# A change to a kernel

A Trainium2 kernel in Tile for eight cores. Each change is traced through the code before it is run; then its result is given, and at the end why.

## The inputs

From the reference program:

~~~python
kernel_name = 'mk_prb_d1_jaxref_r4_4adf6a'
~~~

The reference program's inputs, by name, type and shape, before any split over the cores:

~~~text
L0_attn_x: bfloat16 [1, 2048, 512]
L0_attn_x_q: bfloat16 [1, 1, 512]
L0_attn_x_k: bfloat16 [1, 1, 512]
L0_attn_x_v: bfloat16 [1, 1, 512]
L0_attn_Wq: bfloat16 [512, 512]
L0_attn_Wk: bfloat16 [512, 512]
L0_attn_Wv: bfloat16 [512, 512]
L0_attn_emb0: bfloat16 [1, 1, 512]
L0_attn_emb1: bfloat16 [1, 1, 512]
L0_ffn_Wr: bfloat16 [64, 512]
L0_ffn_router_bias: bfloat16 [64]
L0_ffn_affinity: bfloat16 [64, 4]
L0_ffn_te_W1: bfloat16 [256, 512]
L0_ffn_te_b1: bfloat16 [256]
L0_ffn_te_W2: bfloat16 [4, 256]
L0_ffn_te_b2: bfloat16 [4]
L0_ffn_Wg: bfloat16 [64, 512, 128]
L0_ffn_Wu: bfloat16 [64, 512, 128]
L0_ffn_Wd: bfloat16 [64, 128, 512]
L0_ffn_Sg: bfloat16 [2, 512, 512]
L0_ffn_Su: bfloat16 [2, 512, 512]
L0_ffn_Sd: bfloat16 [2, 512, 512]
~~~

## The kernel

This version passes the check below. Parts that the changes do not touch are left out, as marked.

~~~python
import numpy as np
import ml_dtypes
import concourse.bass as bass
from concourse import mybir
from concourse.kernels.custom_comms.mesh import (
    tile_mesh_allgather_device,
    tile_mesh_alltoall_device,
)
BF = mybir.dt.bfloat16
F32 = mybir.dt.float32
I32 = mybir.dt.int32
U32 = mybir.dt.uint32
ALU = mybir.AluOpType
ACTF = mybir.ActivationFunctionType
AX = mybir.AxisListType
ALL = [list(range(8))]
NT = 18
CAP = 288
NX = NT - 8
T = 2048
# ... lines 21 to 23 left out
def kernel(tc, ins, outs):
# ... lines 25 to 31 left out
    neg = np.where(p_[None, :] >= p_[:, None], 0.0, -30000.0)
    parts_b = [
        ("ident", np.eye(128)), ("ones", np.ones((128, 128))),
        ("ustr", (p_[:, None] < p_[None, :]).astype(np.float64)), ("neg", neg),
# ... lines 36 to 38 left out
    parts_f = [
        ("b1c", rows((e_ // 8) * 64 * 128 + (e_ % 8) * 128)), ("iotahi", rows((np.arange(8)[:, None] * 64 + np.arange(NT)[None, :]).reshape(-1))), ("dconst", rows((7 - e_ % 8) * 128)),
# ... lines 41 to 44 left out
    def build(parts, dt):
# ... lines 46 to 49 left out
        return off, np.concatenate([a for _, a in parts], 1).astype(dt)
# ... lines 51 to 54 left out
    before_d = nc.inline_tensor(np.repeat((np.arange(8)[None, :] < np.arange(8)[:, None]).astype(np.float64), 128, axis=1).astype(ml_dtypes.bfloat16), name="cst_before")
    own_d = nc.inline_tensor(np.concatenate([np.eye(8), np.eye(8, k=-1)], 1).astype(np.float32), name="cst_own")
    xn_own_d = nc.dram_tensor("xn_own_d", [256, 512], BF)
    ret_d = nc.dram_tensor("ret_d", [8 * CAP, 512], BF)
    xn_all_d = ret_d[0:T, :]
    rcv_d = nc.dram_tensor("rcv_d", [8 * CAP + 128, 512], BF)
    from contextlib import ExitStack
    with ExitStack() as st:
        cst = st.enter_context(tc.tile_pool(name="cst", bufs=1))
        wk = st.enter_context(tc.tile_pool(name="wk", bufs=2))
        ps = st.enter_context(tc.tile_pool(name="ps", bufs=1, space=bass.MemoryType.PSUM))
        def ps1(tag, shape, dt=F32):
            return ps.tile(list(shape), dt, tag=tag, bufs=2 if tag in "Sg" else 1, name="ps" + tag)
        def psS(shape=(128, 512), dt=F32):
            return ps1("S", shape, dt)
        turn = [0]
        def psR(shape=(128, 512), dt=F32):
            turn[0] += 1
            return ps1("Sg"[turn[0] % 2], shape, dt)
        ET = mybir.EngineType
        with tc.manual_schedule():
            def after(dma, ev):
                tc.add_manual_dep(getattr(dma, "ins", dma), getattr(ev, "ins", ev).name, mybir.DependencyInfo(mybir.DependencyClass.Sync, mybir.DependencyReason.DATA), reason="keep the DMA rings short")
            cbt = cst.tile(list(cb.shape), BF, name="cbt")
            cft = cst.tile(list(cf.shape), F32, name="cft")
            B = lambda n: cbt[:, offb[n][0]:offb[n][0] + offb[n][1]]
            C = lambda n: cft[:, offf[n][0]:offf[n][0] + offf[n][1]]
            xo = cst.tile([128, 2, 512], BF, name="xo")
# ... lines 83 to 95 left out
            nc.sync.dma_start(out=xo[:], in_=x[0].rearrange("(i p) d -> p i d", p=128))
            nc.scalar.dma_start(out=cbt[:], in_=cb_d[:, :])
            nc.sync.dma_start(out=Wr_n[:], in_=ins["L0_ffn_Wr"][:, :])
            nc.scalar.dma_start(out=te1_n[:], in_=ins["L0_ffn_te_W1"][:, :].rearrange("(o p) d -> p o d", p=128))
            nc.sync.dma_start(out=te2_n[:], in_=ins["L0_ffn_te_W2"][:, :])
            nc.scalar.dma_start(out=cft[:], in_=cf_d[:, :])
            for ci, c in enumerate("qkv"):
                nc.sync.dma_start(out=mix[:, ci, :], in_=ins["L0_attn_x_" + c][0, 0, :].rearrange("(k p) -> p k", p=128))
            nc.scalar.dma_start(out=b1[:], in_=ins["L0_ffn_te_b1"][:].rearrange("(o p) -> p o", p=128))
            nc.scalar.dma_start(out=b2[:], in_=ins["L0_ffn_te_b2"][:].partition_broadcast(128))
# ... lines 106 to 115 stand in the diff
            nc.gpsimd.memset(warm[:], 0.0)
            nc.scalar.activation(warm[:, 0:1], warm[:, 0:1], ACTF.Gelu)
            bs = cst.tile([128, 2, 6], F32, name="bs")
            mv = cst.tile([128, 2, 2], F32, name="mv")
            for i in range(2):
                nc.vector.bn_stats(bs[:, i, :], xo[:, i, :])
# ... lines 122 to 129 left out
            xn = cst.tile([128, 2, 512], BF, name="xn")
            for i in range(2):
                nc.vector.tensor_scalar(xn[:, i, :], xo[:, i, :], mv[:, i, 0:1], rs[:, i:i + 1], op0=ALU.subtract, op1=ALU.mult)
            xT = cst.tile([128, 4, 256], BF, name="xT")
            pt = ps1("t", [128, 4, 256], BF)
            for k in range(4):
                for i in range(2):
                    nc.tensor.transpose(pt[:, k, i * 128:(i + 1) * 128], xo[:, i, k * 128:(k + 1) * 128], identb)
            nc.scalar.copy(xT[:], pt[:])
            pw = ps1("o", [128, 4, 64], BF)
            for k in range(4):
                nc.tensor.transpose(pw[:, k, :], Wr_n[:, k * 128:(k + 1) * 128], identb[0:64, 0:64])
# ... lines 142 to 144 left out
            pt3 = psS((128, 4, 256), BF)
            for k in range(4):
                for o in range(2):
                    nc.tensor.transpose(pt3[:, k, o * 128:(o + 1) * 128], te1_n[:, o, k * 128:(k + 1) * 128], identb)
            nc.scalar.copy(te1T[:], pt3[:])
            pt4 = ps1("y", [128, 2, 4], BF)
            for o in range(2):
                nc.tensor.transpose(pt4[:, o, :], te2_n[:, o * 128:(o + 1) * 128], identb[0:4, 0:4])
            te2T = cst.tile([128, 2, 4], F32, name="te2T")
            nc.vector.tensor_copy(te2T[:], pt4[:])
            pm = ps1("y", [128, 8])
            for k in range(4):
                for i in range(2):
                    nc.tensor.matmul(pm[:, k:k + 1], xn[:, i, k * 128:(k + 1) * 128], B("ones")[:, 0:1], start=(i == 0), stop=(i == 1))
            for k in range(4):
                nc.tensor.matmul(pm[:, 4 + k:5 + k], xn[:, 1, k * 128:(k + 1) * 128], identb[:, 127:128], start=True, stop=True)
# ... lines 161 to 163 left out
            tile_mesh_allgather_device(tc, xma[:], xms[:], "R p k -> S p R k", replica_groups=ALL)
            nc.sync.dma_start(out=xn_own_d[:, :].rearrange("(i p) d -> p i d", p=128), in_=xn[:])
            after(load_wn("k"), ev_xms)
            nc.sync.dma_start(out=ownm[:], in_=own_d[bass.ds(pid, 1), :].partition_broadcast(128))
            nc.sync.dma_start(out=aff[:].rearrange("p e n -> p (e n)"), in_=ins["L0_ffn_affinity"][:, :].rearrange("e n -> (e n)").partition_broadcast(128))
            nc.sync.dma_start(out=bef[:], in_=before_d[bass.ds(pid, 1), :])
            emb = cst.tile([128, 2, 512], BF, name="emb")
            embh = cst.tile([128, 2, 64], BF, name="embh")
            for i in range(2):
                nc.sync.dma_start(out=emb[:, i, :], in_=ins[f"L0_attn_emb{i}"][0, 0, :].partition_broadcast(128))
                nc.sync.dma_start(out=embh[:, i, :], in_=ins[f"L0_attn_emb{i}"][0, 0, bass.ds(pid * 64, 64)].partition_broadcast(128))
            nc.sync.dma_start(out=rcv_d[8 * CAP:8 * CAP + 128, :], in_=zero[:])
            nc.sync.dma_start(out=ret_d[T:8 * CAP, :].rearrange("(n p) d -> p n d", p=128), in_=zero[:].unsqueeze(1).to_broadcast([128, 8 * CAP // 128 - 16, 512]))
            WgS = cst.tile([128, 2, 8, 4, 128], BF, name="WgS")
            WdS = cst.tile([128, 8, 512], BF, name="WdS")
# ... lines 179 to 181 left out
            def load_w(w, h):
                nmn = ("Wg", "Wu")[w]
                return nc.sync.dma_start(out=WgS[:, w, h * 4:h * 4 + 4].rearrange("p e k f -> p e (k f)"), in_=ins["L0_ffn_" + nmn][bass.ds(pid * 8 + h * 4, 4), :, :].rearrange("e (p k) f -> p e (k f)", k=4))
            def load_d(h):
                return nc.sync.dma_start(out=WdS[:, h * 4:h * 4 + 4], in_=ins["L0_ffn_Wd"][bass.ds(pid * 8 + h * 4, 4), :, :].rearrange("e f d -> f e d"))
            def load_s(tl, nmn, i):
                return nc.sync.dma_start(out=tl[:, i], in_=ins["L0_ffn_" + nmn][i].rearrange("(k p) d -> p k d", p=128))
            tile_mesh_allgather_device(tc, xn_all_d, xn_own_d[:, :], replica_groups=ALL)
            xnT = cst.tile([128, 4, 257], BF, name="xnT")
            pt2 = psR((128, 4, 256), BF)
            for k in range(4):
                for i in range(2):
                    nc.tensor.transpose(pt2[:, k, i * 128:(i + 1) * 128], xn[:, i, k * 128:(k + 1) * 128], identb)
            nc.scalar.copy(xnT[:, :, 1:257], pt2[:])
# ... lines 196 to 199 left out
            def mixin(ci):
                for k in range(4):
                    nc.scalar.activation(inT[:, ci, k, :], D[:, k, :], ACTF.Copy, scale=mixf[:, ci, k:k + 1])
            def mixadd(ci):
                nc.vector.tensor_add(inT[:, ci, :, :], inT[:, ci, :, :], xnT[:, :, 1:257])
            wT = {c: cst.tile([128, 4, 512], BF, name=f"wT{c}") for c in "qkv"}
            def wtrans(c):
                for h in range(2):
                    ptw = psR((128, 2, 512), BF)
                    for k in range(2):
                        for o in range(4):
                            nc.tensor.transpose(ptw[:, k, o * 128:(o + 1) * 128], wn[c][:, o, (2 * h + k) * 128:(2 * h + k + 1) * 128], identb)
                    nc.scalar.copy(wT[c][:, 2 * h:2 * h + 2, :], ptw[:])
            pr = ps1("o", [128, 3, 64])
            for k in range(4):
                nc.tensor.matmul(pr[:, 2, :], B("ones"), WrT[:, k, :], start=(k == 0), stop=(k == 3))
# ... lines 216 to 220 left out
            Lraw = cst.tile([128, 2, 64], F32, name="Lraw")
            nm = cst.tile([128, 2], F32, name="nm")
            nc.vector.tensor_scalar(nm[:], mv[:, :, 0], -1.0, None, op0=ALU.mult)
            for i in range(2):
                tmp = wk.tile([128, 64], F32, name="tmpl")
                nc.vector.scalar_tensor_tensor(tmp[:], cs[:], nm[:, i:i + 1], pr[:, i, :], op0=ALU.mult, op1=ALU.add)
                nc.vector.tensor_scalar(Lraw[:, i, :], tmp[:], rs[:, i:i + 1], None, op0=ALU.mult)
            LBr = cst.tile([128, 2, 64], F32, name="LBr")
            bc2 = lambda ap: ap.unsqueeze(1).to_broadcast([128, 2, 64])
            nc.vector.tensor_tensor(LBr[:], Lraw[:], bc2(rb[:]), op=ALU.add)
            wtrans("q")
            xmT = cst.tile([128, 4], F32, name="xmT")
            nc.vector.tensor_reduce(out=xmT[:], in_=xma[:, :, 0:4].rearrange("p r k -> p k r"), axis=AX.X, op=ALU.add)
# ... lines 234 to 238 left out
            with nc.allow_low_precision("one nonzero term"):
                nc.vector.tensor_reduce(out=xnT[:, :, 0], in_=prv[:], axis=AX.X, op=ALU.add)
            nc.vector.tensor_sub(D[:], xnT[:, :, 0:256], xnT[:, :, 1:257])
            ph = ps1("t", [128, 2])
# ... lines 243 to 247 left out
            for o in range(2):
                nc.scalar.activation(h1[:, o, :], ph[:, o:o + 1].to_broadcast([128, 128]), ACTF.Gelu, bias=b1[:, o:o + 1], scale=1.0 / T)
            pz = ps1("t", [128, 4])
            for o in range(2):
                nc.tensor.matmul(pz[:], h1[:, o, :], te2T[:, o, :], start=(o == 0), stop=(o == 1))
            nc.scalar.activation(warm[:, 1:2], warm[:, 1:2], ACTF.Exp)
# ... lines 254 to 256 left out
            nc.vector.tensor_reduce(out=zm[:, 0:1], in_=z[:], axis=AX.X, op=ALU.max, negate=True)
            nc.scalar.activation(z[:], z[:], ACTF.Exp, bias=zm[:, 0:1], accum_out=zm[:, 1:2])
# ... lines 259 to 261 left out
            nc.vector.reciprocal(zm[:, 2:3], zm[:, 1:2])
            nc.vector.tensor_scalar(z[:], z[:], zm[:, 2:3], 0.5, op0=ALU.mult, op1=ALU.mult)
            dom = cst.tile([128, 64], F32, name="dom")
            nc.vector.tensor_scalar(dom[:], aff[:, :, 0], z[:, 0:1], None, op0=ALU.mult)
            for n in range(1, 4):
                nc.vector.scalar_tensor_tensor(dom[:], aff[:, :, n], z[:, n:n + 1], dom[:], op0=ALU.mult, op1=ALU.add)
            mixadd(0)
# ... lines 269 to 283 stand in the diff
            rep = cst.tile([128, 2, 64], F32, name="rep")
            for i in range(2):
                nc.vector.max(v8[:, i, :], LB[:, i, :])
            nc.vector.memset(v8[:, :, 4:8], 3.0e38)
            for i in range(2):
                nc.vector.match_replace(out=rep[:, i, :], in_to_replace=v8[:, i, :], in_values=LB[:, i, :], imm_value=-3.0e38)
            M = cst.tile([128, 2, 64], BF, name="M")
            nc.vector.tensor_tensor(M[:], LB[:], rep[:], op=ALU.is_gt)
# ... lines 292 to 303 stand in the diff
            pb = ps1("t", [128, 2, 64])
            inc = cst.tile([128, 2, 64], BF, name="inc")
            Mf = M[:].rearrange("p i e -> p (i e)")
            incf = inc[:].rearrange("p i e -> p (i e)")
            nc.vector.tensor_tensor_scan(incf, B("rm64"), Mf, 0.0, op0=ALU.mult, op1=ALU.add)
            rk = cst.tile([128, 3, 64], F32, name="rk")
            nc.vector.tensor_copy(rk[:], pk[:])
            nc.vector.tensor_mul(incf, incf, Mf)
            for w in range(2):
                for r in range(8):
                    nc.tensor.matmul(pb[:, w, :], B("ones")[0:1, :] if w else bef[:, r * 128:(r + 1) * 128], cnt[:, r, :], start=(r == 0), stop=(r == 7))
            mixadd(1)
            qk(1, "k")
# ... lines 317 to 319 left out
            tile_mesh_alltoall_device(tc, A[:], qks[:], "R p S t -> S p R t", replica_groups=ALL)
            loc = cst.tile([128, 64], F32, name="loc")
            nc.vector.tensor_tensor_scan(loc[:], B("rm8"), rk[:, 0, :], 0.0, op0=ALU.mult, op1=ALU.add)
            nc.vector.tensor_sub(loc[:], loc[:], rk[:, 0, :])
            Qp = cst.tile([128, 2, 64], F32, name="Qp")
            nc.vector.tensor_tensor(Qp[:], rk[:, 1:3, :], bc2(loc[:]), op=ALU.add)
            nc.vector.tensor_scalar(Qp[:], Qp[:], 511.0, -256.0, op0=ALU.min, op1=ALU.add)
            def pick(dst, src):
                for i in range(2):
                    for j in range(4):
# ... lines 330 to 336 stand in the diff
            nc.vector.tensor_scalar(nti[:, 1, :], nti[:, 0, :], 7, None, op0=ALU.arith_shift_right)
            ntx = cst.tile([128, 64], F32, name="ntx")
            nc.vector.tensor_scalar(ntx[:], nti[:, 1, :], -1.0, 0.0, op0=ALU.add, op1=ALU.max)
            gr = cst.tile([128, 2, 64], F32, name="gr")
            nc.vector.tensor_tensor(gr[:], rk[:, 1:3, :], bc2(pb[:, 0, :]), op=ALU.add)
            Xi = cst.tile([128, 64], F32, name="Xi")
            nc.vector.tensor_tensor_scan(Xi[:], B("rm8"), ntx[:], 0.0, op0=ALU.mult, op1=ALU.add)
# ... lines 344 to 348 left out
            nc.vector.scalar_tensor_tensor(tt[:], gr[:], 128.0, bc2(dd[:]), op0=ALU.is_ge, op1=ALU.mult)
            nc.vector.tensor_tensor(gr[:], gr[:], bc2(C("b1c")), op=ALU.add)
# ... lines 351 to 353 left out
            pj = w8("pj")
            pick(pj, tt)
            pji = cst.tile([128, 5, 8], I32, name="pji")
# ... lines 357 to 361 left out
            hl = cst.tile([128, 4, 8], F32, name="hl")
            ev_hl = nc.vector.tensor_copy(hl[:], pji[:, 1:5, :])
            v1, ovq = w8("v1"), w8("ovq")
            v2 = hl[:, 3, :]
            nc.vector.tensor_scalar(ovq[:], hl[:, 2, :], CAP - 256.0, 1.0e6, op0=ALU.is_ge, op1=ALU.mult)
            nc.vector.tensor_scalar(v1[:], hl[:, 2, :], 0.0, -2.0, op0=ALU.is_ge, op1=ALU.mult)
            nc.vector.tensor_add(hl[:, 0, :], hl[:, 0, :], ovq[:])
            nc.vector.scalar_tensor_tensor(v1[:], v1[:], 1.0, C("tl1"), op0=ALU.add, op1=ALU.mult)
            hb = cst.tile([128, 4, 8], BF, name="hb")
# ... lines 371 to 376 stand in the diff
                for k in range(4):
                    nc.tensor.matmul(pv_[:], inT[:, 2, k, i * 128:(i + 1) * 128], wT["v"][:, k, :], start=(k == 0), stop=(k == 3))
                nc.scalar.activation(vs[:, i, :], pv_[:], ACTF.Tanh, scale=0.5)
            tile_mesh_alltoall_device(tc, va[:].rearrange("p (r i) f -> p r i f", i=2)[:, :, :, 0:64], vs[:], "R p i (S f) -> S p R i f", replica_groups=ALL)
            shg = cst.tile([128, 8, 256], BF, name="shg", tag="wTk")
            shu = cst.tile([128, 8, 2, 256], BF, name="shu")
            def shared_in(m):
                pg = psR((128, 2, 256))
                for w, tl in ((0, Sg), (1, Su)):
                    for k in range(4):
                        nc.tensor.matmul(pg[:, w, :], tl[:, m // 4, k, (m % 4) * 128:(m % 4 + 1) * 128], xnT[:, k, 1:257], start=(k == 0), stop=(k == 3))
                nc.scalar.activation(shg[:, m, :], pg[:, 0, :], ACTF.Tanh, scale=0.5)
                nc.scalar.copy(shu[:, m], pg[:])
            for m in range(4):
                shared_in(m)
# ... lines 392 to 396 left out
            hoh = cst.tile([128, 8, 8 * NT], BF, name="hoh", tag="bef")
            ptb = ps1("o", [128, 2, 8 * NT])
            b8 = lambda ap, n: ap.unsqueeze(2).to_broadcast([128, 8, n])
            nc.vector.tensor_tensor(oh0[:], B("iota128").unsqueeze(1).to_broadcast([128, 8, 128]), b8(hb[:, 1, :], 128), op=ALU.is_equal)
            nc.vector.tensor_tensor(oh[:, 0], oh0[:], b8(hb[:, 2, :], 128), op=ALU.mult)
            nc.vector.tensor_tensor(oh[:, 1], oh0[:], b8(hb[:, 3, :], 128), op=ALU.mult)
            for c in range(8):
                (nc.gpsimd if c in (1, 3, 5) else nc.vector).tensor_scalar(hoh[:, c, :], C("iotahi"), hl[:, 0, c:c + 1], None, op0=ALU.is_equal)
            for w in range(2):
                for c in range(8):
                    nc.tensor.matmul(ptb[:, w, :], oh[:, w, c, :], hoh[:, c, :], start=(c == 0), stop=(c == 7))
            tb = cst.tile([128, 8, 2, NT], BF, name="tb")
# ... lines 409 to 418 stand in the diff
            nc.vector.tensor_scalar(hold[:], Af, -TH, -0.5, op0=ALU.is_ge, op1=ALU.add)
            nc.vector.tensor_scalar(up[:], Af, TH, -0.5, op0=ALU.is_gt, op1=ALU.add)
            Xo = cst.tile([128, 8, 8], F32, name="Xo")
            nc.vector.tensor_tensor(Xo[:], Xi[:].rearrange("p (c e) -> p e c", c=8), ownm[:, 0:8].unsqueeze(1).to_broadcast([128, 8, 8]), op=ALU.mult)
            Xow = w8("Xow")
            nc.vector.tensor_reduce(out=Xow[:], in_=Xo[:], axis=AX.X, op=ALU.add)
# ... lines 425 to 427 left out
            nc.vector.tensor_reduce(out=tef[:], in_=tec[:], axis=AX.X, op=ALU.add)
            tei = cst.tile([128, NX], I32, name="tei")
            nc.vector.tensor_scalar(tei[:], tef[:], 7.0, None, op0=ALU.min)
            wn_ = lambda n, dt=F32: cst.tile([128, NT], dt, name=n)
            nz = cst.tile([128, 8, NT], F32, name="nz")
            ev_nz = nc.vector.scalar_tensor_tensor(nz[:], rt[:, :, 0, :], 0.0, C("src256").unsqueeze(2).to_broadcast([128, 8, NT]), op0=ALU.not_equal, op1=ALU.mult)
            so, s1, s2, ab = wn_("so"), wn_("s1"), wn_("s2"), wn_("ab")
            nc.vector.tensor_reduce(out=so[:], in_=nz[:].rearrange("p r n -> p n r"), axis=AX.X, op=ALU.add)
            nc.vector.tensor_reduce(out=s1[:], in_=rt[:, :, 0, :].rearrange("p r n -> p n r"), axis=AX.X, op=ALU.add)
            nc.vector.scalar_tensor_tensor(ab[:], s1[:], -1.0, s1[:], op0=ALU.mult, op1=ALU.max)
            nc.vector.tensor_scalar(ab[:], ab[:], -1.0, 0.0, op0=ALU.add, op1=ALU.max)
            gidx, sidx = wn_("gidx", I32), wn_("sidx", I32)
            ev_g = nc.vector.tensor_tensor(gidx[:], ab[:], so[:], op=ALU.add)
            nc.vector.tensor_reduce(out=s2[:], in_=rt[:, :, 1, :].rearrange("p r n -> p n r"), axis=AX.X, op=ALU.add)
            nc.vector.scalar_tensor_tensor(s2[:], so[:], CAP / 256.0, s2[:], op0=ALU.mult, op1=ALU.add)
# ... lines 443 to 450 left out
            for s in range(NT):
                xg = cst.tile([128, 512], BF, name=f"xg{s}")
                ev = nc.gpsimd.indirect_dma_start(out=xg[:], out_offset=None, in_=ret_d[:, :], in_offset=bass.IndirectOffsetOnAxis(ap=gidx[:, s:s + 1], axis=0))
                xgs.append(xg)
                if s == 1:
                    after(load_w(1, 1), ev)
                if s == 3:
                    after(load_d(1), ev)
                if s in (7, 9):
                    after(load_s((Sg, Su)[s == 9], ("Sg", "Su")[s == 9], 1), ev)
                if s in (13, 15):
# ... lines 462 to 511 stand in the diff
            nc.vector.tensor_scalar(hm[:, 1, :], pji[:, 1, :], 6, None, op0=ALU.arith_shift_right)
            nc.vector.tensor_scalar(ovf[:], hm[:, 0, :], float(NT), None, op0=ALU.is_ge)
            nc.vector.tensor_tensor(ovf[:], ovf[:], ovq[:], op=ALU.max)
            nc.vector.tensor_scalar(ovf[:], ovf[:], 1.0, None, op0=ALU.min)
# ... lines 516 to 530 stand in the diff
                nc.vector.memset(mx[:], -3.0e38)
                fbt = cst.tile([128, 1792], BF, name="fbt", tag="wnq")
                ml = cst.tile([128, 16, 65], BF, name="ml", tag="qks")
                fw = fbt[:, 0:1024].rearrange("p (w k f) -> p w k f", w=2, k=4)
                fd = fbt[:, 1024:1536]
                fh = fbt[:, 1536:1792]
                nc.vector.memset(ml[:], 0.0)
                for tt_ in range(16):
                    for c in range(tt_ // 4 + 1):
# ... lines 540 to 546 stand in the diff
                mx1 = cst.tile([128, 16], F32, name="mx1")
                nc.vector.tensor_reduce(out=mx1[:], in_=mx[:], axis=AX.X, op=ALU.max)
                nc.vector.tensor_scalar(ml[:, :, 64], mx1[:], -1.0, None, op0=ALU.mult)
                for tt_ in range(16):
# ... lines 551 to 556 stand in the diff
                fo = cst.tile([128, 2, 64], F32, name="fo")
                nc.vector.tensor_tensor(fL[:], Lraw[:], bc2(dom[:]), op=ALU.add)
                nc.vector.tensor_reduce(out=fn[:, :, 0], in_=fL[:], axis=AX.X, op=ALU.max, negate=True)
                for i in range(2):
                    nc.scalar.activation(fE[:, i, :], fL[:, i, :], ACTF.Exp, bias=fn[:, i, 0:1], accum_out=fn[:, i, 1:2])
                    nc.vector.scalar_tensor_tensor(fE[:, i, :], fE[:, i, :], 1.0, M[:, i, :], op0=ALU.mult, op1=ALU.mult, accum_out=fn[:, i, 2:3])
                nc.vector.scalar_tensor_tensor(fn[:, :, 3], fn[:, :, 1], 1e-8, fn[:, :, 2], op0=ALU.mult, op1=ALU.add)
                nc.vector.reciprocal(fn[:, :, 3], fn[:, :, 3])
                nc.vector.memset(fo[:], 0.0)
                for i in range(2):
                    for j in range(4):
                        c = i * 4 + j
                        nc.vector.scalar_tensor_tensor(fL[:, i, :], inc[:, i, :], float(j + 1), ovf[:, c:c + 1].to_broadcast([128, 64]), op0=ALU.is_equal, op1=ALU.mult)
# ... lines 570 to 572 left out
                with tc.For_i(0, 64) as fe:
                    for w, nmn in ((0, "Wg"), (1, "Wu")):
                        nc.sync.dma_start(out=fw[:, w], in_=ins["L0_ffn_" + nmn][bass.ds(fe, 1), :, :].rearrange("e (k p) f -> p (e k) f", p=128))
                    nc.sync.dma_start(out=fd, in_=ins["L0_ffn_Wd"][bass.ds(fe, 1), :, :].rearrange("e f d -> f (e d)"))
                    pS = psS((128, 2, 256))
                    for w in range(2):
                        for k in range(4):
                            nc.tensor.matmul(pS[:, w, :], fw[:, w, k, :], xnT[:, k, 1:257], start=(k == 0), stop=(k == 3))
                    nc.scalar.activation(ft[:], pS[:, 0, :], ACTF.Tanh, scale=0.5)
                    nc.vector.scalar_tensor_tensor(ft[:], ft[:], 1.0, pS[:, 0, :], op0=ALU.add, op1=ALU.mult)
                    nc.vector.scalar_tensor_tensor(fh, ft[:], 0.5, pS[:, 1, :], op0=ALU.mult, op1=ALU.mult)
                    for i in range(2):
# ... lines 585 to 682 stand in the diff
~~~

## The check

Each version is built for the chip and then run in the instruction-level simulator with its race detector on. The run must end, and the outputs must be finite and agree with the reference within bounds. A version can fail by a data race, a semaphore race, a deadlock, NaN or inf, wrong values, a read of memory that it has not written, or a refusal by the build. The simulator fills memory that was never written with NaN and refuses most reads of bytes that still belong to an earlier tile. Tile gives a tile its slot at its first write; tiles of one tag take their slots in the order in which the code first writes them, while other ready work may be reordered; a deadlock over slots is found when the kernel is built. The race detector takes semaphore waits and drains, with what follows from them, as order. Queue order serves between TensorE's matmuls and transposes, except in the row-tile case below; on another engine it does not order a compute instruction's write after an earlier compute instruction's read, whatever the distance. It also counts as data races, when nothing orders them, two engines on one PSUM bank and 32-partition quadrant, reads included; two matmuls from different row tiles of one tiling mode into one bank and quadrant; and two Pool instructions in which different Q7 cores both read or both write the same 16 partitions, the cores being counted from each operand's start partition. A wait on an engine's compute instruction covers its earlier compute instructions. Most reads of SBUF or PSUM bytes last written under another tensor's name are refused, padding included.

## Change 1, to the kernel above

~~~diff
--- before.py
+++ after.py
@@ -106,10 +106,12 @@
             nc.scalar.dma_start(out=rb[:], in_=ins["L0_ffn_router_bias"][:].partition_broadcast(128))
             load_wn("q")
             kbt = cst.tile([65, T], BF, name="kbt")
+            qb = cst.tile([65, T], BF, name="qb")
             va = cst.tile([128, 16, 65], BF, name="va")
             zero = cst.tile([128, 512], BF, name="zero")
             nc.gpsimd.memset(zero[:], 0.0)
             nc.gpsimd.memset(kbt[64:65, :], 1.0)
+            nc.gpsimd.memset(qb[64:65, :], 0.0)
             nc.gpsimd.memset(va[:, :, 64:65], 1.0)
             identb = B("ident")
             warm = cst.tile([1, 2], F32, name="warm")
@@ -269,15 +271,15 @@
             after(load_wn("v"), ev_z)
             qks = cst.tile([128, 8, 256], BF, name="qks")
             qks4 = qks[:].rearrange("p (m two) t -> p two m t", two=2)
-            def qk(ci, c):
-                for h in range(2):
+            def qk(ci, c, hs=None):
+                for h in (range(2) if hs is None else hs):
                     pq = psR((128, 2, 256))
                     for m in range(2):
                         for k in range(4):
                             nc.tensor.matmul(pq[:, m, :], wT[c][:, k, (2 * h + m) * 128:(2 * h + m + 1) * 128], inT[:, ci, k, :], start=(k == 0), stop=(k == 3))
                     for two in range(2):
                         nc.scalar.copy(qks4[ci * 64:(ci + 1) * 64, two, 2 * h:2 * h + 2], pq[two * 64:(two + 1) * 64])
-            qk(0, "q")
+            qk(0, "q", (0,))
             LB = cst.tile([128, 2, 64], F32, name="LB")
             nc.vector.tensor_tensor(LB[:], LBr[:], bc2(dom[:]), op=ALU.add)
             v8 = cst.tile([128, 2, 8], F32, name="v8")
@@ -292,12 +294,17 @@
             pk = ps1("y", [128, 3, 64])
             for i in range(2):
                 nc.tensor.matmul(pk[:, 0, :], B("ones"), M[:, i, :], start=(i == 0), stop=(i == 1))
+            qk(0, "q", (1,))
             cown = cst.tile([1, 64], BF, name="cown")
             nc.vector.tensor_copy(cown[:], pk[0:1, 0, :])
             embm = cst.tile([128, 512], F32, name="embm")
             base = cst.tile([128, 2, 512], F32, name="base")
             cnt = cst.tile([1, 8, 64], BF, name="cnt")
             tile_mesh_allgather_device(tc, cnt[:], cown[:], "R p e -> S p R e", replica_groups=ALL)
+            nc.gpsimd.tensor_tensor(embm[:], emb[:, 0, :], emb[:, 1, :], op=ALU.add)
+            nc.gpsimd.tensor_scalar(embm[:], embm[:], 0.5, None, op0=ALU.mult)
+            for i in range(2):
+                nc.gpsimd.tensor_tensor(base[:, i, :], embm[:], xo[:, i, :], op=ALU.add)
             nc.tensor.matmul(pk[:, 1, :], B("ustr"), M[:, 0, :], start=True, stop=True)
             nc.tensor.matmul(pk[:, 2, :], B("ones"), M[:, 0, :], start=True, stop=False)
             nc.tensor.matmul(pk[:, 2, :], B("ustr"), M[:, 1, :], start=False, stop=True)
@@ -330,7 +337,6 @@
                         junk = wk.tile([128, 64], F32, name="junk", bufs=4)
                         nc.vector.scalar_tensor_tensor(junk[:], inc[:, i, :], float(j + 1), src[:, i, :], op0=ALU.is_equal, op1=ALU.mult, accum_out=dst[:, i * 4 + j:i * 4 + j + 1])
             w8 = lambda n, dt=F32: cst.tile([128, 8], dt, name=n)
-            mixadd(2)
             nti = cst.tile([128, 2, 64], I32, name="nti")
             ev_cnt = nc.vector.tensor_scalar(nti[:, 0, :], pb[:, 1, :], 127.0, None, op0=ALU.add)
             after(load_s(Sg, "Sg", 0), ev_cnt)
@@ -371,6 +377,7 @@
             nc.vector.tensor_copy(hb[:, 1, :], hl[:, 1, :])
             nc.vector.tensor_copy(hb[:, 2, :], v1[:])
             nc.vector.tensor_copy(hb[:, 3, :], v2)
+            mixadd(2)
             vs = cst.tile([128, 2, 512], BF, name="vs", tag="xT")
             for i in range(2):
                 pv_ = psR()
@@ -409,10 +416,6 @@
             nc.vector.tensor_copy(tb[:].rearrange("p s w n -> p w s n"), ptb[:].rearrange("p w (s n) -> p w s n", s=8))
             rt = cst.tile([128, 8, 2, NT], BF, name="rt")
             tile_mesh_alltoall_device(tc, rt[:].rearrange("p r v n -> p r (v n)"), tb[:].rearrange("p s v n -> p s (v n)"), "R p S f -> S p R f", replica_groups=ALL)
-            nc.gpsimd.tensor_tensor(embm[:], emb[:, 0, :], emb[:, 1, :], op=ALU.add)
-            nc.gpsimd.tensor_scalar(embm[:], embm[:], 0.5, None, op0=ALU.mult)
-            for i in range(2):
-                nc.gpsimd.tensor_tensor(base[:, i, :], embm[:], xo[:, i, :], op=ALU.add)
             Af = A[:].rearrange("p r t -> p (r t)")
             hold = cst.tile([128, T], BF, name="hold", tag="wnq")
             up = cst.tile([128, T], BF, name="up", tag="wnk")
@@ -462,50 +465,137 @@
                     after(load_s(Sd, "Sd", s == 15), ev)
             bits = cst.tile([128, T], BF, name="bits", tag="inT")
             nc.vector.tensor_tensor_scan(bits[:], up[:], hold[:], -0.5, op0=ALU.max, op1=ALU.min)
-            def ffn(s0):
+            fst = {}
+            def fT(s0, eng):
                 pair = (s0, s0 + 1)
-                wgv, wdv = {}, {}
-                for s in pair:
-                    if s < 8:
-                        wgv[s] = lambda w, k, s=s: WgS[:, w, s, k, :]
-                        wdv[s] = WdS[:, s, :]
-                    else:
-                        ev = nc.tensor.value_load(tei[0:1, s - 8:s - 7], min_val=0, max_val=7)
-                        wgv[s] = lambda w, k, ev=ev: WgS[:, w, bass.ds(ev, 1), k, :].rearrange("p a f -> p (a f)")
-                        wdv[s] = WdS[:, bass.ds(ev, 1), :].rearrange("p a d -> p (a d)")
                 ptx = ps1("t", [128, 2, 4, 128], BF)
                 for b, s in enumerate(pair):
                     xgk = xgs[s][:].rearrange("s (p k) -> s k p", k=4)
                     for k in range(4):
                         nc.tensor.transpose(ptx[:, b, k, :], xgk[:, k, :], identb)
                 xgT = wk.tile([128, 2, 4, 128], BF, name="xgT", bufs=2)
-                (nc.scalar.copy if s0 == 0 else nc.vector.tensor_copy)(xgT[:, 0], ptx[:, 0])
+                eng(xgT[:, 0], ptx[:, 0])
                 nc.scalar.copy(xgT[:, 1], ptx[:, 1])
+                fst[s0] = xgT
+            def fG(s0):
+                pair = (s0, s0 + 1)
+                xgT = fst[s0]
                 pg = ps1("g", [128, 2, 2, 128])
+                wdv = {}
                 for b, s in enumerate(pair):
+                    if s < 8:
+                        wgv = lambda w, k: WgS[:, w, s, k, :]
+                        wdv[s] = WdS[:, s, :]
+                    else:
+                        ev = nc.tensor.value_load(tei[0:1, s - 8:s - 7], min_val=0, max_val=7)
+                        wgv = lambda w, k: WgS[:, w, bass.ds(ev, 1), k, :].rearrange("p a f -> p (a f)")
+                        wdv[s] = WdS[:, bass.ds(ev, 1), :].rearrange("p a d -> p (a d)")
                     for w in range(2):
                         for k in range(4):
-                            nc.tensor.matmul(pg[:, w, b, :], wgv[s](w, k), xgT[:, b, k, :], start=(k == 0), stop=(k == 3))
+                            nc.tensor.matmul(pg[:, w, b, :], wgv(w, k), xgT[:, b, k, :], start=(k == 0), stop=(k == 3))
                 th = wk.tile([128, 2, 128], F32, name="the", bufs=3)
                 nc.scalar.activation(th[:], pg[:, 0], ACTF.Tanh, scale=0.5)
+                fst[s0] = (pg, th, wdv)
+            def fH(s0):
+                pg, th, wdv = fst[s0]
                 nc.vector.scalar_tensor_tensor(th[:], th[:], 1.0, pg[:, 0], op0=ALU.add, op1=ALU.mult)
                 hT = wk.tile([128, 2, 128], BF, name="hT", bufs=3)
                 nc.vector.tensor_tensor(hT[:], th[:], pg[:, 1], op=ALU.mult)
+                fst[s0] = (hT, wdv)
+            def fY(s0, eng):
+                pair = (s0, s0 + 1)
+                hT, wdv = fst[s0]
                 py = ps1("y", [128, 2, 512])
                 ye = wk.tile([128, 2, 512], BF, name="ye", bufs=3)
                 for b, s in enumerate(pair):
                     nc.tensor.matmul(py[:, b, :], hT[:, b, :], wdv[s], start=True, stop=True)
-                    (nc.scalar.copy if b else nc.vector.tensor_copy)(ye[:, b, :], py[:, b, :])
-                for b, s in enumerate(pair):
+                    (nc.scalar.copy if b else eng)(ye[:, b, :], py[:, b, :])
+                fst[s0] = ye
+            def fS(s0):
+                ye = fst[s0]
+                for b, s in enumerate((s0, s0 + 1)):
                     ins_ = nc.gpsimd.indirect_dma_start(out=ret_d[:, :], out_offset=bass.IndirectOffsetOnAxis(ap=sidx[:, s:s + 1], axis=0), in_=ye[:, b, :], in_offset=None, bounds_check=8 * CAP - 1, oob_is_err=False)
                     ins_ = getattr(ins_, "ins", ins_)
                     if s:
                         tc.declare_no_dep(ins_, group="ret", reason="the slots of different tiles return to different rows")
                     tc.add_to_no_dep_group("ret", ins_)
-            qb = bits[0:65]
+            qt = qb[:].rearrange("p (g b i q) -> p g b i q", g=2, b=4, i=2)
+            atts = [cst.tile([128, 8, 64], BF, name=f"att{i}") for i in range(2)]
+            def score(i, g, jt):
+                b0 = max(0, -((8 * g + i - jt) // 2))
+                w = 512 - b0 * 128
+                diag = 8 * g + 2 * b0 + i == jt
+                pS = psS()
+                nc.tensor.matmul(pS[:, 0:w], kbt[:, jt * 128:(jt + 1) * 128], qt[:, g, b0:4, i, :], start=True, stop=not diag)
+                if diag:
+                    nc.tensor.matmul(pS[:, 0:128], identb, B("neg"), start=False, stop=True)
+                Pt = wk.tile([128, 512], BF, name="Pt", bufs=4)
+                nc.scalar.activation(Pt[:, 0:w], pS[:, 0:w], ACTF.Exp, scale=4.0)
+                return Pt, b0 * 128, w
+            def value(i, g, jt, po, sc):
+                Pt, lo, w = sc
+                nc.tensor.matmul(po[:, lo:512], va[:, jt, :], Pt[:, 0:w], start=(jt == 0), stop=(jt == 8 * g + 6 + i))
+            def norm_a(po):
+                oT = wk.tile([65, 512], BF, name="oT")
+                nc.vector.tensor_copy(oT[:], po[:])
+                return oT
+            def norm_b(i, g, oT):
+                pot = psS((128, 4, 66), BF)
+                for b in range(4):
+                    nc.tensor.transpose(pot[:, b, 0:65], oT[:, b * 128:(b + 1) * 128], identb[0:65, 0:65])
+                rd = wk.tile([128, 4], F32, name="rd")
+                nc.vector.reciprocal(rd[:], pot[:, :, 64])
+                nc.vector.tensor_scalar(rd[:], rd[:], 0.5, None, op0=ALU.mult)
+                for b in range(4):
+                    nc.vector.scalar_tensor_tensor(atts[i][:, g * 4 + b, :], pot[:, b, 0:64], rd[:, b:b + 1], dE[:], op0=ALU.mult, op1=ALU.mult)
+            def attention(i):
+                pend, tail = [], []
+                for _ in range(1):
+                    for g in range(2):
+                        po = ps1("o", [65, 512])
+                        for jt in range(8 * g + 7 + i):
+                            pend.append((i, g, jt, po, score(i, g, jt)))
+                            if len(pend) > 2:
+                                v = pend.pop(0)
+                                value(*v)
+                                if tail and v[2] >= 1:
+                                    norm_b(*tail.pop())
+                                if v[2] == 8 * v[1] + 6 + v[0]:
+                                    tail.append((v[0], v[1], norm_a(v[3])))
+                            yield
+                while pend:
+                    v = pend.pop(0)
+                    value(*v)
+                if tail:
+                    norm_b(*tail.pop())
+                norm_b(i, 1, norm_a(po))
+                yield
+            units = [attention(i) for i in range(2)]
+            def att_(n, i=0):
+                for _ in range(n):
+                    next(units[i], None)
             nc.vector.tensor_copy(kbt[0:64, :], bits[64:128, :])
-            kb = kbt[:]
-            ffn(0)
+            nc.vector.tensor_copy(qb[0:64, :], bits[0:64, :])
+            V_ = nc.vector.tensor_copy
+            A_ = nc.scalar.copy
+            fT(0, A_)
+            fG(0)
+            fT(2, A_)
+            fH(0)
+            fG(2)
+            fY(0, A_)
+            fS(0)
+            dE = cst.tile([128, 64], F32, name="dE")
+            nc.vector.tensor_tensor(dE[:], embh[:, 1, :], embh[:, 0, :], op=ALU.subtract)
+            fH(2)
+            att_(2)
+            fT(4, V_)
+            att_(1)
+            fG(4)
+            fY(2, V_)
+            fS(2)
+            fH(4)
+            att_(2)
             hm = cst.tile([128, 2, 8], I32, name="hm")
             ovf = w8("ovf")
             nc.vector.tensor_scalar(hm[:, 0, :], pji[:, 1, :], 63, None, op0=ALU.bitwise_and)
@@ -516,15 +606,84 @@
             am = cst.tile([128, 3], F32, name="am")
             nc.vector.tensor_reduce(out=am[:, 0:1], in_=ovf[:], axis=AX.X, op=ALU.max)
             nc.vector.tensor_reduce(out=am[:, 1:2], in_=bits[:], axis=AX.X, op=ALU.max, apply_absolute_value=True)
-            nc.vector.tensor_scalar(bits[64:65, :], bits[64:65, :], 0.0, None, op0=ALU.mult)
             nc.vector.tensor_scalar(am[:, 1:2], am[:, 1:2], 0.5, 1.0, op0=ALU.is_le, op1=ALU.subtract)
             bad = cst.tile([128, 1], BF, name="bad")
             nc.vector.tensor_tensor(bad[:], am[:, 0:1], am[:, 1:2], op=ALU.subtract)
-            pbad = ps1("o", [1, 1])
+            pbad = ps1("t", [1, 1])
             nc.tensor.matmul(pbad[:], bad[:], B("ones")[:, 0:1], start=True, stop=True)
             badi = cst.tile([1, 1], I32, name="badi")
             nc.vector.tensor_scalar(badi[:], pbad[:], 0.0, None, op0=ALU.is_gt)
-            ffn(2)
+            fT(6, V_)
+            att_(1)
+            fG(6)
+            fY(4, V_)
+            fS(4)
+            fH(6)
+            att_(2)
+            fT(8, V_)
+            att_(1)
+            fG(8)
+            fY(6, V_)
+            fS(6)
+            fH(8)
+            att_(2)
+            L = cst.tile([128, 2, 64], F32, name="L")
+            nc.vector.tensor_tensor(L[:], Lraw[:], bc2(dom[:]), op=ALU.add)
+            nmx = cst.tile([128, 2, 4], F32, name="nmx")
+            nc.vector.tensor_reduce(out=nmx[:, :, 0], in_=L[:], axis=AX.X, op=ALU.max, negate=True)
+            E = cst.tile([128, 2, 64], F32, name="E")
+            sE = cst.tile([128, 2, 64], F32, name="sE")
+            wj = w8("wj")
+            for i in range(2):
+                nc.scalar.activation(E[:, i, :], L[:, i, :], ACTF.Exp, bias=nmx[:, i, 0:1], accum_out=nmx[:, i, 1:2])
+                nc.vector.scalar_tensor_tensor(sE[:, i, :], E[:, i, :], 1.0, M[:, i, :], op0=ALU.mult, op1=ALU.mult, accum_out=nmx[:, i, 2:3])
+            pick(wj, sE)
+            nc.vector.scalar_tensor_tensor(nmx[:, :, 3], nmx[:, :, 1], 1e-8, nmx[:, :, 2], op0=ALU.mult, op1=ALU.add)
+            nc.vector.reciprocal(nmx[:, :, 3], nmx[:, :, 3])
+            nc.vector.tensor_scalar(nmx[:, :, 3], nmx[:, :, 3], 0.5, None, op0=ALU.mult)
+            nov, rrow = w8("nov"), w8("rrow")
+            nc.vector.scalar_tensor_tensor(rrow[:], hm[:, 1, :], float(CAP), hl[:, 2, :], op0=ALU.mult, op1=ALU.add)
+            nc.vector.tensor_scalar(rrow[:], rrow[:], 256.0, None, op0=ALU.add)
+            nc.vector.tensor_scalar(nov[:], ovf[:], -1.0, 1.0, op0=ALU.mult, op1=ALU.add)
+            for i in range(2):
+                nc.vector.scalar_tensor_tensor(wj[:, i * 4:i * 4 + 4], wj[:, i * 4:i * 4 + 4], nmx[:, i, 3:4], nov[:, i * 4:i * 4 + 4], op0=ALU.mult, op1=ALU.mult)
+            rri = w8("rri", I32)
+            nc.vector.scalar_tensor_tensor(rrow[:], ovf[:], 16384.0, rrow[:], op0=ALU.mult, op1=ALU.add)
+            nc.vector.tensor_scalar(rri[:], rrow[:], 8.0 * CAP, None, op0=ALU.min)
+            fT(10, V_)
+            att_(1)
+            fG(10)
+            fY(8, V_)
+            fS(8)
+            fH(10)
+            att_(2)
+            dg = cst.tile([128, 8, 128], BF, name="dg", tag="xn")
+            for c in range(8):
+                nc.vector.tensor_scalar(dg[:, c, :], identb, wj[:, c:c + 1], None, op0=ALU.mult)
+            fT(12, V_)
+            att_(1)
+            fG(12)
+            fY(10, V_)
+            fS(10)
+            fH(12)
+            att_(2)
+            fT(14, V_)
+            att_(1)
+            fG(14)
+            fY(12, V_)
+            fS(12)
+            fH(14)
+            att_(2)
+            fT(16, V_)
+            att_(1)
+            fG(16)
+            fY(14, V_)
+            fS(14)
+            fH(16)
+            att_(2)
+            fY(16, V_)
+            fS(16)
+            att_(100)
             bv = nc.values_load(badi[0:1, 0:1], engines=[ET.PE, ET.Activation, ET.DVE, ET.SP, ET.Pool], min_val=0, max_val=1)
             with tc.If(bv > 0):
                 mx = cst.tile([128, 16, 4], F32, name="mx")
@@ -540,7 +699,7 @@
                         w = min(512, (tt_ + 1) * 128 - c * 512)
                         diag = c == tt_ // 4
                         pS = psS()
-                        nc.tensor.matmul(pS[:, 0:w], qb[0:64, tt_ * 128:(tt_ + 1) * 128], kb[0:64, c * 512:c * 512 + w], start=True, stop=not diag)
+                        nc.tensor.matmul(pS[:, 0:w], qb[0:64, tt_ * 128:(tt_ + 1) * 128], kbt[0:64, c * 512:c * 512 + w], start=True, stop=not diag)
                         if diag:
                             nc.tensor.matmul(pS[:, w - 128:w], B("neg"), identb, start=False, stop=True)
                         nc.vector.tensor_reduce(out=mx[:, tt_, c:c + 1], in_=pS[:, 0:w], axis=AX.X, op=ALU.max)
@@ -551,6 +710,11 @@
                     pS = psS()
                     nc.tensor.matmul(pS[0:65, 0:128], ml[:, tt_, :], identb, start=True, stop=True)
                     nc.vector.tensor_copy(qb[64:65, tt_ * 128:(tt_ + 1) * 128], pS[64:65, 0:128])
+                for g in range(2):
+                    po = ps1("o", [65, 512])
+                    for jt in range(8 * g + 7):
+                        value(0, g, jt, po, score(0, g, jt))
+                    norm_b(0, g, norm_a(po))
                 fL = cst.tile([128, 2, 64], F32, name="fL")
                 fE = cst.tile([128, 2, 64], F32, name="fE")
                 fn = cst.tile([128, 2, 4], F32, name="fn")
@@ -585,98 +749,47 @@
                         pS = psS()
                         nc.tensor.matmul(pS[:], fh[:, i * 128:(i + 1) * 128], fd, start=True, stop=True)
                         nc.vector.scalar_tensor_tensor(base[:, i, :], pS[:], fE[:, i, bass.ds(fe, 1)], base[:, i, :], op0=ALU.mult, op1=ALU.add)
-        tc.no_sync_barrier()
-        with tc.manual_schedule(engines={ET.Pool, ET.SP}):
-            for s in range(4, NT, 2):
-                ffn(s)
-            qt = qb.rearrange("p (g b i q) -> p g b i q", g=2, b=4, i=2)
-            dE = cst.tile([128, 64], F32, name="dE")
-            nc.vector.tensor_tensor(dE[:], embh[:, 1, :], embh[:, 0, :], op=ALU.subtract)
-            atrs = []
-            def attention(i):
-                att = cst.tile([128, 8, 64], BF, name=f"att{i}")
-                for g in range(2):
-                    po = ps1("o", [65, 512])
-                    njt = 8 * g + 7 + i
-                    for jt in range(njt):
-                        b0 = max(0, -((8 * g + i - jt) // 2))
-                        lo = b0 * 128
-                        w = 512 - lo
-                        diag = 8 * g + 2 * b0 + i == jt
-                        pS = psS()
-                        nc.tensor.matmul(pS[:, 0:w], kb[:, jt * 128:(jt + 1) * 128], qt[:, g, b0:4, i, :], start=True, stop=not diag)
-                        if diag:
-                            nc.tensor.matmul(pS[:, 0:128], identb, B("neg"), start=False, stop=True)
-                        Pt = wk.tile([128, 512], BF, name="Pt", bufs=4)
-                        nc.scalar.activation(Pt[:, 0:w], pS[:, 0:w], ACTF.Exp, scale=4.0)
-                        nc.tensor.matmul(po[:, lo:512], va[:, jt, :], Pt[:, 0:w], start=(jt == 0), stop=(jt == njt - 1))
-                    oT = wk.tile([65, 512], BF, name="oT")
-                    nc.vector.tensor_copy(oT[:], po[:])
-                    pot = ps1("o", [128, 4, 66], BF)
-                    for b in range(4):
-                        nc.tensor.transpose(pot[:, b, 0:65], oT[:, b * 128:(b + 1) * 128], identb[0:65, 0:65])
-                    rd = wk.tile([128, 4], F32, name="rd")
-                    nc.vector.reciprocal(rd[:], pot[:, :, 64])
-                    nc.vector.tensor_scalar(rd[:], rd[:], 0.5, None, op0=ALU.mult)
-                    for b in range(4):
-                        nc.vector.scalar_tensor_tensor(att[:, g * 4 + b, :], pot[:, b, 0:64], rd[:, b:b + 1], dE[:], op0=ALU.mult, op1=ALU.mult)
-                return att
-            for m in range(4, 8):
-                shared_in(m)
-            att0 = attention(0)
-            L = cst.tile([128, 2, 64], F32, name="L")
-            nc.vector.tensor_tensor(L[:], Lraw[:], bc2(dom[:]), op=ALU.add)
-            nmx = cst.tile([128, 2, 4], F32, name="nmx")
-            nc.vector.tensor_reduce(out=nmx[:, :, 0], in_=L[:], axis=AX.X, op=ALU.max, negate=True)
-            E = cst.tile([128, 2, 64], F32, name="E")
-            sE = cst.tile([128, 2, 64], F32, name="sE")
-            wj = w8("wj")
-            for i in range(2):
-                nc.scalar.activation(E[:, i, :], L[:, i, :], ACTF.Exp, bias=nmx[:, i, 0:1], accum_out=nmx[:, i, 1:2])
-                nc.vector.scalar_tensor_tensor(sE[:, i, :], E[:, i, :], 1.0, M[:, i, :], op0=ALU.mult, op1=ALU.mult, accum_out=nmx[:, i, 2:3])
-            pick(wj, sE)
-            nc.vector.scalar_tensor_tensor(nmx[:, :, 3], nmx[:, :, 1], 1e-8, nmx[:, :, 2], op0=ALU.mult, op1=ALU.add)
-            nc.vector.reciprocal(nmx[:, :, 3], nmx[:, :, 3])
-            nc.vector.tensor_scalar(nmx[:, :, 3], nmx[:, :, 3], 0.5, None, op0=ALU.mult)
-            nov, rrow = w8("nov"), w8("rrow")
-            nc.vector.scalar_tensor_tensor(rrow[:], hm[:, 1, :], float(CAP), hl[:, 2, :], op0=ALU.mult, op1=ALU.add)
-            nc.vector.tensor_scalar(rrow[:], rrow[:], 256.0, None, op0=ALU.add)
-            nc.vector.tensor_scalar(nov[:], ovf[:], -1.0, 1.0, op0=ALU.mult, op1=ALU.add)
-            for i in range(2):
-                nc.vector.scalar_tensor_tensor(wj[:, i * 4:i * 4 + 4], wj[:, i * 4:i * 4 + 4], nmx[:, i, 3:4], nov[:, i * 4:i * 4 + 4], op0=ALU.mult, op1=ALU.mult)
-            rri = w8("rri", I32)
-            nc.vector.scalar_tensor_tensor(rrow[:], ovf[:], 16384.0, rrow[:], op0=ALU.mult, op1=ALU.add)
-            nc.vector.tensor_scalar(rri[:], rrow[:], 8.0 * CAP, None, op0=ALU.min)
-            dg = cst.tile([128, 8, 128], BF, name="dg", tag="xn")
-            for c in range(8):
-                nc.vector.tensor_scalar(dg[:, c, :], identb, wj[:, c:c + 1], None, op0=ALU.mult)
             tile_mesh_alltoall_device(tc, rcv_d[0:8 * CAP, :], ret_d[:, :], "R (S q) d -> S (R q) d", sizes={"q": CAP}, replica_groups=ALL)
             rgs = []
             for c in range(8):
                 rg = cst.tile([128, 512], BF, name=f"rg{c}", tag=f"xg{c}")
                 nc.gpsimd.indirect_dma_start(out=rg[:], out_offset=None, in_=rcv_d[:, :], in_offset=bass.IndirectOffsetOnAxis(ap=rri[:, c:c + 1], axis=0))
                 rgs.append(rg)
+            atr = [cst.tile([128, 8, 64], BF, name=f"atr{i}") for i in range(2)]
+            def a2a(i):
+                tile_mesh_alltoall_device(tc, atr[i][:], atts[i][:], "R p S f -> S p R f", replica_groups=ALL)
+            for m in range(4, 8):
+                shared_in(m)
+                att_(3, 1)
             hsT = cst.tile([128, 8, 256], BF, name="hsT", tag="wTq")
             for m in range(0, 8, 2):
                 nc.vector.scalar_tensor_tensor(hsT[:, m:m + 2, :], shg[:, m:m + 2, :], 1.0, shu[:, m:m + 2, 0, :], op0=ALU.add, op1=ALU.mult)
                 nc.vector.tensor_tensor(hsT[:, m:m + 2, :], hsT[:, m:m + 2, :], shu[:, m:m + 2, 1, :], op=ALU.mult)
             ga = cst.tile([128, 2, 8, 512], BF, name="ga", tag="big0")
-            def finish(i, att):
+            def shared_out(i):
                 py = ps1("t", [128, 512])
                 for m in range(8):
                     nc.tensor.matmul(py[:], hsT[:, m, i * 128:(i + 1) * 128], Sd[:, m // 4, m % 4, :], start=(m == 0), stop=(m == 7))
                 nc.vector.scalar_tensor_tensor(base[:, i, :], py[:], 0.5, base[:, i, :], op0=ALU.mult, op1=ALU.add)
+            def combine(i):
                 pf = ps1("y", [128, 512])
                 for j in range(4):
                     c = i * 4 + j
                     nc.tensor.matmul(pf[:], dg[:, c, :], rgs[c][:], start=(j == 0), stop=(j == 3))
                 nc.vector.tensor_add(base[:, i, :], base[:, i, :], pf[:])
-                atr = cst.tile([128, 8, 64], BF, name=f"atr{i}")
-                tile_mesh_alltoall_device(tc, atr[:], att[:], "R p S f -> S p R f", replica_groups=ALL)
+            def final(i):
                 fin = cst.tile([128, 512], BF, name=f"fin{i}")
-                nc.vector.tensor_add(fin[:], base[:, i, :], atr[:].rearrange("p r f -> p (r f)"))
+                nc.vector.tensor_add(fin[:], base[:, i, :], atr[i][:].rearrange("p r f -> p (r f)"))
                 tile_mesh_allgather_device(tc, ga[:, i], fin[:], "R p d -> S p R d", replica_groups=ALL)
                 nc.sync.dma_start(out=out[0].rearrange("(r i p) d -> p i r d", p=128, i=2)[:, i], in_=ga[:, i])
-            finish(0, att0)
-            att1 = attention(1)
-            finish(1, att1)
+            a2a(0)
+            att_(3, 1)
+            shared_out(0)
+            att_(3, 1)
+            combine(0)
+            final(0)
+            shared_out(1)
+            combine(1)
+            att_(100, 1)
+            a2a(1)
+            final(1)
~~~

### Trace

1. Hunks in order.
 - New `qb [65,T]` BF tile with a Pool memset of row 64.
 - `qk` takes `hs`; the q projection is split into h=0 and h=1 around the `pk[:, 0]` matmul (tags S and g).
 - Pool work on `embm` and `base` moves up behind the `cnt` allgather.
 - `mixadd(2)` moves to just before `vs`.
 - `ffn` is split into `fT` (tag t, `xgT`), `fG` (g, `the`, registers), `fH` (`hT`), `fY` (y, `ye`) and `fS` (scatter).
 - Attention becomes generators (S, o, `Pt`, `oT`, `rd`); `pot` moves from tag o to S and `pbad` from o to t.
 - The zeroing of `bits[64:65]` goes; L, E, `wj`, `rri` and `dg` move before the `If`; the `If` recomputes attention 0.
 - `no_sync_barrier` and the inner `manual_schedule` go; the tail is reordered inside the outer one.

2. `qb`: who writes all 65 rows? `nc.gpsimd.memset(qb[64:65, :], 0.0)` writes row 64 and `nc.vector.tensor_copy(qb[0:64, :], bits[0:64, :])` writes rows 0 to 63. Both are printed before the first `att_(2)`. The view has 2·4·2·128 = 2048 columns, equal to T. `kbt` has row 64 at 1.0 and rows 0 to 63 from `bits[64:128]`. The product of row 64 is 0, as the removed scaling of `bits[64:65]` gave. `am` reads `bits`, which nobody alters now. Every byte is written under the name `qb`.

3. The split `qk`: `(0,)` gives one psR tile, and `(1,)` the other after `pk`. The columns `2*h:2*h + 2` of `qks4` are 0:2 and 2:4, on partitions 0 to 63. Both come before the alltoall of `qks`. `pk` lies in tag y, away from S and g, so its accumulation bits are not touched. The second half waits for nothing made after it.

4. Pool move: `emb` is loaded by SP DMAs printed earlier, `xo` by the first DMA, and `embm` and `base` are declared just above. All operands are SBUF and start at partition 0, so each Q7 core keeps its own 16 partitions; Tile also orders the dependent steps by semaphores. SP reaches the `emb` loads after `ev_xms`, which needs no Pool addition. No cycle appears there.

5. `mixadd(2)` still precedes the `pv_` matmuls, the printed readers of `inT[:, 2]`. The producer `mixin(2)` is in left-out lines; it preceded the old, earlier place, so the later place still follows it.

6. FFN, first trips: `fT(0)` fills t; ACT copies both halves; `fG(0)` takes one g slot (2·2·128·4 = 2048 bytes, one bank); `fT(2)` reuses t; `fH(0)` frees g and `the`; `fG(2)` takes the other g slot; `fY(0)` takes y (two banks). Middle: `fT(8)`, `fG(8)`, `fY(6)`, `fS(6)`, `fH(8)`. Last: `fT(16)`, `fG(16)`, `fY(14)`, `fS(14)`, `fH(16)`, then `fY(16)`, `fS(16)`. At most two `xgT`, two `hT` and one or two `ye` are live against 2, 3 and 3 buffers. No slot needs an instruction behind itself.

7. Do the lambdas bind late? `wgv` uses `s` or `ev` in the same loop turn, before rebinding. `wdv[s]` is an AP built at once with its register, kept until `fY`, one group later. At most four values are live. The index `s - 8` runs 0 to 9 and `NX` is 10.

8. `ptx` is read by DVE for b=0 and ACT for b=1 in one bank. The Trainium skill's PSUM page makes read against read a collision, but Tile serializes two engines on one bank of one tensor. `py` halves lie in different banks, and `pg[:, 0]` on DVE follows ACT's tanh through `th`.

9. Attention generator, unit 0: g=0 has 7 trips, g=1 has 15. At trip jt=2 `value` for jt=0 is emitted, with `start`. Entering g=1, the new `po` is only named; its first write is `value(g=1, jt=0)`. Before that come `value(g=0, jt=6)`, with stop = 8·0+6+0, and `norm_a` of the old `po`. So the single o slot is read out before reuse, and `norm_b` follows at jt=1. The final drain emits the last two g=1 values, then both norms. Diagonal check: g=0, i=0, jt=6 gives b0=3, w=128, diag 6=6; i=1, jt=7 gives b0=3, diag 7=7.

10. Slots S: a score tile is freed by its Exp; three `Pt` can pend, of 4. `pot` takes the other S slot and DVE frees it. `po` is open while other PE groups run, but in other banks, so no `first_mm` clears its bits. `pbad` in t sits between the copies of `fT(4)` and the transposes of `fT(6)`, and `badi` reads it out. PSUM banks: S 2, g 2, t 1, o 1, y 2, total 8.

11. `dE` is written before the first `att_(2)`, hence before any `norm_b`. `hm`, `ovf` and `hl` precede `rrow`; `nmx` and `wj` precede `dg`. `dg` reuses tag xn, whose readers are the early transposes, the `pm` matmuls and one DMA.

12. Scatters: `fS(0)` writes `ret_d` while gathers read it. The group excuses only scatter against scatter; the gathers are not in it in the printed lines, so Tile holds the scatters behind them. All 18 gathers are issued on Pool earlier, so PE at `fT(16)` does not depend on a later Pool instruction.

13. The `If`: unit 0 is drained by `att_(100)` first, so no tile is open across it. Inside, row 64 of `qb` gets the negated maxima and `value(0, g, jt, po, score(...))` redoes `atts[0]`. Unit 1 starts after and reads the same `qb`. Both halves are consistent on either path.

14. Tail: collective order stays `rcv_d`, `a2a(0)`, gather 0, `a2a(1)`, gather 1. Pool's `rg` gathers need only peers' first alltoall. SP's output DMA of half 0 needs peers' `fin0`, which need `a2a(0)`, issued earlier everywhere. `att_(100, 1)` precedes `a2a(1)`, so all `atts[1]` writers come first. `shared_out` uses t and `combine` y, free by then. Losing the barrier removes no data wait, as Tile derives those from accesses.

15. Space: `qb` adds 4096 bytes per partition; the other new tiles replace ones of the same size. The total cannot be formed, and the large printed tiles do not suggest the 208 KiB limit.

16. No fault follows from the printed lines. The riskiest access is the reuse of the one o bank across g; `tail.append((v[0], v[1], norm_a(v[3])))`, emitted before the next group's first `value`, closes it. The forecast is a pass, with residual doubt over SBUF space and left-out lines.

Verdict before the run: it passes the check (chance of passing: 78 in 100).

### Result

The version passed the check.

## Why change 1 passed

A near version deadlocked:

~~~text
concourse.bass_interp.DeadlockException: Deadlock detected!
Tile Pt_1765 (needed by I-1568, BassTileConditionalBlock from kernel.py::690) is waiting for a slot of tag 'Pt' (without tag= or offset=, a tile's tag is its name) of pool 'wk' (bufs=4); only 2 of that tag's slots are held (by Pt_1545, Pt_1551), but this control-flow block can't start until as many are free as its body uses.
If the tiles on a line above must be live at the same time, raise bufs= for their tag or give some of them another tag.
[cut]
~~~

From that version to this one:

~~~diff
--- before.py
+++ after.py
@@ -549,7 +549,7 @@
                 for b in range(4):
                     nc.vector.scalar_tensor_tensor(atts[i][:, g * 4 + b, :], pot[:, b, 0:64], rd[:, b:b + 1], dE[:], op0=ALU.mult, op1=ALU.mult)
-            def attention():
+            def attention(i):
                 pend, tail = [], []
-                for i in range(2):
+                for _ in range(1):
                     for g in range(2):
                         po = ps1("o", [65, 512])
@@ -564,6 +564,4 @@
                                     tail.append((v[0], v[1], norm_a(v[3])))
                             yield
-                    if i == 1:
-                        break
                 while pend:
                     v = pend.pop(0)
@@ -571,10 +569,10 @@
                 if tail:
                     norm_b(*tail.pop())
-                norm_b(1, 1, norm_a(po))
+                norm_b(i, 1, norm_a(po))
                 yield
-            units = attention()
-            def att_(n):
+            units = [attention(i) for i in range(2)]
+            def att_(n, i=0):
                 for _ in range(n):
-                    next(units, None)
+                    next(units[i], None)
             nc.vector.tensor_copy(kbt[0:64, :], bits[64:128, :])
             nc.vector.tensor_copy(qb[0:64, :], bits[0:64, :])
@@ -686,5 +684,5 @@
             fY(16, V_)
             fS(16)
-            att_(5)
+            att_(100)
             bv = nc.values_load(badi[0:1, 0:1], engines=[ET.PE, ET.Activation, ET.DVE, ET.SP, ET.Pool], min_val=0, max_val=1)
             with tc.If(bv > 0):
@@ -763,5 +761,5 @@
             for m in range(4, 8):
                 shared_in(m)
-                att_(3)
+                att_(3, 1)
             hsT = cst.tile([128, 8, 256], BF, name="hsT", tag="wTq")
             for m in range(0, 8, 2):
@@ -786,12 +784,12 @@
                 nc.sync.dma_start(out=out[0].rearrange("(r i p) d -> p i r d", p=128, i=2)[:, i], in_=ga[:, i])
             a2a(0)
-            att_(3)
+            att_(3, 1)
             shared_out(0)
-            att_(3)
+            att_(3, 1)
             combine(0)
             final(0)
             shared_out(1)
             combine(1)
-            att_(100)
+            att_(100, 1)
             a2a(1)
             final(1)
~~~

The riskiest place is `with tc.If(bv > 0)`, whose body calls `score` and so allocates `Pt` (bufs=4) in the same pool as the attention running around it. The message gives the rule: the block "can't start until as many are free as its body uses".

In the near version one generator ran `for i in range(2)` with `pend` carried from unit 0 into unit 1. The printed calls before the `If` are 2 + 7·3 = 23, and `att_(5)` makes 28 trips. Unit 0 takes 7 + 15 = 22, so 6 trips of unit 1 were done and `pend` kept two tiles. The message reports two held, `Pt_1545` and `Pt_1551`. Their `value` matmuls, the only printed readers of `Pt`, were issued only by `att_` calls after the `If`, so the block and the tiles wait on each other. This is a build-time deadlock; no program exists for a chip.

Here `attention(i)` is one generator per unit, so `while pend` empties unit 0's list at its own end. The 23rd call, the `att_(2)` after `fH(16)`, reaches that drain, and `att_(100)` only finishes the generator. Unit 1 is first called after the `If`, so no attention `Pt` is open across it.

The trace in hindsight. The forecast was right. Step 13 decided it: "so no tile is open across it" is the property the near version lacked. Its "unit 0 is drained by att_(100) first" is false: 23 calls precede that line, unit 0 has 22 yielding trips, and the 23rd call already drains it.

Step 8's "ptx is read by DVE for b=0" is false for `fT(0, A_)` and `fT(2, A_)`, where ACT copies both halves.

Step 5 rested on the left-out `mixin(2)`, and step 15 on an unformed total. The pass settles both for this build and simulator only. Step 16 put the riskiest access at the o bank, while the near version's message names `Pt` slots.

To carry over. When software-pipelined work is interleaved, under `tc.manual_schedule()`, around a Tile conditional whose body allocates the same tags, count the generator calls before the block and check that no tile of those tags with a reader issued after it is still held, unless as many slots are free as the body uses.
